# A change to a kernel

A Trainium2 kernel in Tile. Each change is traced through the code before it is run; then its result is given, and at the end why.

## The inputs

The reference program's inputs, by name, type and shape:

~~~text
L0_attn_hidden_states: float32 [2, 1024, 512]
L0_attn_Wq: float32 [512, 1024]
L0_attn_Wk: float32 [512, 1024]
L0_attn_Wv: float32 [512, 2048]
L0_attn_Wg: float32 [512, 2048]
L0_attn_Ws: float32 [512, 1024]
L0_attn_Wo: float32 [2048, 512]
L0_attn_g_norm_weight: float32 [128]
L0_ffn_w_router: float32 [2, 512]
L0_ffn_w_fc: float32 [2, 2048, 512]
L0_ffn_w_proj: float32 [2, 512, 2048]
~~~

## The kernel

This version passes the check below.

~~~python
from contextlib import ExitStack
import concourse.bass as bass
import concourse.tile as tile
from concourse.ap import dram_disjoint_views
from concourse import mybir
from concourse.bass import ts
from concourse.masks import make_identity
from concourse._compat import with_exitstack
F32 = mybir.dt.float32
AF = mybir.ActivationFunctionType
ALU = mybir.AluOpType
AX = mybir.AxisListType
P = 128
B, T, D = 2, 1024, 512
NT = B * T // P
NBLK = B * T // 512
DC = D // P
NE, HID = 2, 2048
HQ = 512
NHQ = HID // HQ
H, DK, DV, M = 16, 64, 128, 64
HG = 4
NG = H // HG
NPR = HG // 2
NC = T // P
EPS = 1e-5
PASSES = (4, 4, 4, 2, 2, 1)
NPASS = len(PASSES)
STARTS = [P * sum(PASSES[:j]) for j in range(NPASS)]
NSLOT = P * sum(PASSES)
REGION = NSLOT + P
ROW = D + 4
NOTOK = 1 << 20
GROUPS = (4, 4, 4, 2, 1, 1)
@with_exitstack
def tile_macaron(
    ctx: ExitStack,
    tc: tile.TileContext,
    x_in: bass.AP,
    w_fc: bass.AP,
    w_proj: bass.AP,
    w_router: bass.AP,
    w_q: bass.AP,
    w_ks: bass.AP,
    w_v: bass.AP,
    w_g: bass.AP,
    w_o: bass.AP,
    g_norm: bass.AP,
    out: bass.AP,
):
    nc = tc.nc
    PSUM = bass.MemoryType.PSUM
    const = ctx.enter_context(tc.tile_pool(name="const", bufs=1))
    xpool = ctx.enter_context(tc.tile_pool(name="xres", bufs=1))
    xtp = ctx.enter_context(tc.tile_pool(name="xnT", bufs=NBLK))
    wpool = ctx.enter_context(tc.tile_pool(name="weights", bufs=7))
    work = ctx.enter_context(tc.tile_pool(name="work", bufs=2))
    small = ctx.enter_context(tc.tile_pool(name="small", bufs=3))
    ps2 = ctx.enter_context(tc.tile_pool(name="ps2", bufs=2, space=PSUM))
    ps1 = ctx.enter_context(tc.tile_pool(name="ps1", bufs=1, space=PSUM))
    rows = xpool.tile([P, NT, ROW], F32, tag="x", name="x")
    x = [rows[:, i, 0:D] for i in range(NT)]
    for i in range(NT):
        nc.sync.dma_start(out=x[i], in_=x_in[i])
    ident = const.tile([P, P], F32, tag="ident", name="ident")
    make_identity(nc, ident)
    ones = const.tile([P, P], F32, tag="ones", name="ones")
    nc.gpsimd.memset(ones, 1.0)
    causal = const.tile([P, NPR, P], F32, tag="causal", name="causal")
    for h in range(NPR):
        nc.gpsimd.affine_select(
            out=causal[:, h, :],
            in_=ones,
            pattern=[[1, P]],
            compare_op=ALU.is_ge,
            fill=0.0,
            base=0,
            channel_multiplier=-1,
        )
    eps = const.tile([P, 1], F32, tag="eps", name="eps")
    nc.gpsimd.memset(eps, EPS)
    strict = const.tile([P, P], F32, tag="strict", name="strict")
    nc.gpsimd.tensor_tensor(strict, causal[:, 0, :], ident, ALU.subtract)
    wr = const.tile([P, DC, NE], F32, tag="wr", name="wr")
    nc.sync.dma_start(out=wr.rearrange("p c e -> p (c e)"), in_=w_router)
    wdif = const.tile([P, DC], F32, tag="wdif", name="wdif")
    nc.vector.tensor_tensor(wdif, wr[:, :, 0], wr[:, :, 1], ALU.subtract)
    wd = const.tile([P, D], F32, tag="wd", name="wd")
    wdp = ps1.tile([P, D], F32, tag="st", name="wdp")
    for dc in range(DC):
        dg = small.tile([P, P], F32, tag="dg", name=f"dg{dc}", bufs=2)
        nc.vector.tensor_scalar(dg, ident, wdif[:, dc : dc + 1], None, ALU.mult)
        nc.tensor.matmul(wdp[:, ts(dc, P)], lhsT=ones, rhs=dg, start=True, stop=True)
    nc.scalar.copy(wd, wdp)
    toki = const.tile([P, NT], mybir.dt.int32, tag="toki", name="toki")
    nc.gpsimd.iota(toki, pattern=[[P, NT]], base=0, channel_multiplier=1)
    tokid = const.tile([P, NT], F32, tag="tokid", name="tokid")
    nc.gpsimd.tensor_copy(tokid, toki)
    tili = const.tile([P, NT], mybir.dt.int32, tag="tili", name="tili")
    nc.gpsimd.iota(tili, pattern=[[P, NT]], base=0, channel_multiplier=0)
    tile0 = const.tile([P, NT], F32, tag="tile0", name="tile0")
    nc.gpsimd.tensor_copy(tile0, tili)
    zero16 = const.tile([P, NT], F32, tag="zero16", name="zero16")
    nc.gpsimd.memset(zero16, 0.0)
    caps = const.tile([P, NPASS], F32, tag="caps", name="caps")
    starts = const.tile([P, NPASS], F32, tag="starts", name="starts")
    least = const.tile([P, 5], F32, tag="least", name="least")
    for j in range(NPASS):
        nc.gpsimd.memset(caps[:, j : j + 1], float(PASSES[j]))
        nc.gpsimd.memset(starts[:, j : j + 1], float(STARTS[j] // P))
    for j, v in enumerate((4, 8, 12, 2, 4)):
        nc.gpsimd.memset(least[:, j : j + 1], float(v))
    nc.gpsimd.tensor_copy(
        rows[:, :, ROW - 1 : ROW].bitcast(mybir.dt.int32), toki.unsqueeze(2)
    )
    blank = const.tile([P, ROW], F32, tag="blank", name="blank")
    nc.gpsimd.memset(blank[:, 0 : ROW - 1], 0.0)
    nc.gpsimd.memset(blank[:, ROW - 1 : ROW].bitcast(mybir.dt.int32), NOTOK)
    gn = const.tile([P, 1], F32, tag="gn", name="gn")
    nc.sync.dma_start(out=gn, in_=g_norm)
    gnh = const.tile([P, 1], F32, tag="gnh", name="gnh")
    nc.vector.tensor_scalar(gnh, gn, 0.5, None, ALU.mult)
    sk_st, sv_st = [], []
    for b in range(B):
        sk = const.tile([P, NPR, 2 * M], F32, tag=f"sk{b}", name=f"sk{b}")
        sv = const.tile([P, NPR, 2 * DV], F32, tag=f"sv{b}", name=f"sv{b}")
        nc.gpsimd.memset(sk, 0.0)
        nc.gpsimd.memset(sv, 0.0)
        sk_st.append(sk)
        sv_st.append(sv)
    xs = tc.dram_tile([NE * REGION, ROW], F32, name="xs")
    xs_views = dram_disjoint_views(xs, NT + NE)
    x1 = tc.dram_tile([NT * P, D], F32, name="x1")
    x1_views = dram_disjoint_views(x1, NSLOT // P)
    out_views = dram_disjoint_views(out.rearrange("n p d -> (n p) d"), NSLOT // P)
    def load_w(src, name):
        t = wpool.tile([P, src.shape[1]], F32, tag="w", name=name)
        nc.sync.dma_start(out=t, in_=src)
        return t
    def norm_stats(blk, ph):
        mv = small.tile([P, 4, 2], F32, tag="mv", name=f"mv{ph}_{blk}")
        for j in range(4):
            st = small.tile([P, 6], F32, tag="bnst", name=f"bnst{ph}_{blk}_{j}")
            nc.vector.bn_stats(st, x[blk * 4 + j])
            nc.vector.bn_aggr(mv[:, j, :], st)
        rstd = small.tile([P, 4], F32, tag="rstd", name=f"rstd{ph}_{blk}")
        nc.scalar.activation(rstd, mv[:, :, 1], AF.Sqrt, bias=eps)
        nc.vector.reciprocal(rstd, rstd)
        return mv, rstd
    def layernorm_T(blk, ph):
        mv, rstd = norm_stats(blk, ph)
        xT = xtp.tile([P, DC, 512], F32, tag="xnT", name=f"xnT{ph}_{blk}")
        for j in range(4):
            xn = work.tile([P, D], F32, tag="og", name=f"xn{ph}_{blk}_{j}")
            nc.vector.tensor_scalar(
                xn, x[blk * 4 + j], mv[:, j, 0:1], rstd[:, j : j + 1],
                ALU.subtract, ALU.mult,
            )
            tp = ps1.tile([P, DC, P], F32, tag="tr", name=f"lt{ph}_{blk}_{j}")
            for dc in range(DC):
                nc.tensor.transpose(tp[:, dc, :], xn[:, ts(dc, P)], ident)
            nc.scalar.copy(xT[:, :, ts(j, P)], tp)
        return xT
    A_TAGS = ("kET", "v", "sg", "msk")
    OP_TAGS = ((ps2, "at"), (ps2, "at"), (ps1, "ok"), (ps1, "ov"))
    def small_t(shape, tag, name, dt=F32, bufs=2):
        return small.tile(shape, dt, tag=tag, name=name, bufs=bufs)
    def sort_tokens(ph):
        V = nc.vector
        e1 = small_t([P, NT], "e1", f"e1{ph}")
        run = small_t([P, NT], "run", f"run{ph}")
        before = small_t([P, NT], "bef", f"bef{ph}")
        pos = small_t([P, NT], "pos", f"pos{ph}", mybir.dt.int32)
        i0 = 0
        for n in GROUPS:
            g = slice(i0, i0 + n)
            nm = f"{ph}_{i0}"
            for i in range(i0, i0 + n):
                st = small.tile([P, 6], F32, tag="bnst", name=f"bnst{ph}_{i}")
                nc.vector.bn_stats(st, x[i])
                nc.vector.bn_aggr(rows[:, i, D : D + 2], st)
                prod = work.tile([P, D], F32, tag="oT", name=f"pr{ph}_{i}")
                nc.vector.scalar_tensor_tensor(
                    prod, x[i], rows[:, i, D : D + 1], wd, ALU.subtract, ALU.mult,
                    accum_out=rows[:, i, D + 2 : D + 3],
                )
            V.tensor_scalar(e1[:, g].unsqueeze(2), rows[:, g, D + 2 : D + 3], 0.0, None, ALU.is_lt)
            rstd = rows[:, g, D + 1 : D + 2]
            nc.scalar.activation(rstd, rstd, AF.Sqrt, bias=eps)
            V.reciprocal(rstd, rstd)
            V.tensor_tensor_scan(
                run[:, g], e1[:, g], zero16[:, 0:n],
                run[:, i0 - 1 : i0] if i0 else 0.0, ALU.add, ALU.add,
            )
            V.tensor_tensor(before[:, g], run[:, g], e1[:, g], ALU.subtract)
            rp = ps1.tile([P, NT], F32, tag="st", name=f"rp{nm}")
            nc.tensor.matmul(rp[:, 0:n], lhsT=strict, rhs=e1[:, g], start=True, stop=False)
            nc.tensor.matmul(rp[:, 0:n], lhsT=ones, rhs=before[:, g], start=False, stop=True)
            if i0 + n == NT:
                total = ps1.tile([P, 1], F32, tag="ok", name=f"n1{ph}")
                nc.tensor.matmul(total, lhsT=ones, rhs=run[:, NT - 1 : NT], start=True, stop=True)
            r0 = small_t([P, n], "r0", f"r0{nm}")
            r1 = small_t([P, n], "r1", f"r1{nm}")
            V.tensor_tensor(r0, tokid[:, g], rp[:, 0:n], ALU.subtract)
            V.scalar_tensor_tensor(r1, rp[:, 0:n], float(REGION), r0, ALU.add, ALU.subtract)
            V.tensor_tensor(r1, r1, e1[:, g], ALU.mult)
            V.tensor_tensor(pos[:, g], r0, r1, ALU.add)
            for i in range(i0, i0 + n):
                nc.gpsimd.indirect_dma_start(
                    out=xs_views[i][:, :],
                    out_offset=bass.IndirectOffsetOnAxis(ap=pos[:, i : i + 1], axis=0),
                    in_=rows[:, i, :],
                    in_offset=None,
                )
            i0 += n
        n1 = small_t([P, 1], "n1", f"n1s{ph}")
        V.tensor_copy(n1, total)
        tab = small_t([P, 2 + 2 * NPASS], "tab", f"tab{ph}", mybir.dt.int32)
        V.tensor_scalar(tab[:, 0:1], n1, -1.0, float(NT * P), ALU.mult, ALU.add)
        V.tensor_scalar(tab[:, 1:2], n1, float(REGION), None, ALU.add)
        k0 = small_t([P, 1], "k0", f"k0{ph}")
        lt = small_t([P, NT], "lt", f"lt{ph}")
        V.tensor_scalar(lt, tile0, n1, float(NT * P), ALU.add, ALU.is_lt)
        V.tensor_reduce(k0, lt, AX.X, ALU.add)
        tk = small_t([P, NPASS], "tk", f"tk{ph}")
        q = small_t([P, 1], "q", f"q{ph}")
        V.tensor_scalar(tk[:, 0:3], least[:, 0:3], k0, None, ALU.is_le)
        V.tensor_reduce(q, tk[:, 0:3], AX.X, ALU.add)
        V.scalar_tensor_tensor(k0, q, -4.0, k0, ALU.mult, ALU.add)
        V.tensor_scalar(tk[:, 3:5], least[:, 3:5], k0, None, ALU.is_le)
        V.tensor_reduce(q, tk[:, 3:5], AX.X, ALU.add)
        V.scalar_tensor_tensor(tk[:, 5:6], q, -2.0, k0, ALU.mult, ALU.add)
        V.tensor_scalar(tab[:, 2 : 2 + NPASS], tk, -1.0, 1.0, ALU.mult, ALU.add)
        own = small_t([P, NPASS], "own", f"own{ph}")
        f0 = small_t([P, NPASS], "f0", f"f0{ph}")
        f1 = small_t([P, NPASS], "f1", f"f1{ph}")
        V.tensor_tensor(f1, tk, caps, ALU.mult)
        V.tensor_tensor_scan(own, f1, zero16[:, 0:NPASS], 0.0, ALU.add, ALU.add)
        V.tensor_tensor(f0, own, f1, ALU.subtract)
        V.tensor_tensor(f1, starts, f0, ALU.subtract)
        V.tensor_scalar(f1, f1, float(REGION // P), None, ALU.add)
        V.tensor_tensor(f0, f0, f1, ALU.subtract)
        V.tensor_tensor(f0, f0, tk, ALU.mult)
        V.tensor_tensor(f0, f0, f1, ALU.add)
        V.tensor_scalar(tab[:, 2 + NPASS :], f0, float(P), None, ALU.mult)
        ld = nc.sync.value_load
        for e in range(NE):
            end = ld(tab[0:1, e : e + 1], min_val=e * REGION, max_val=e * REGION + NT * P)
            for t in range(1 + e):
                nc.sync.dma_start(
                    out=xs_views[NT + e][bass.ds(end + t * P, P), :], in_=blank
                )
        first = [
            ld(tab[0:1, 2 + NPASS + j : 3 + NPASS + j], min_val=0, max_val=NE * REGION - PASSES[j] * P)
            for j in range(NPASS)
        ]
        ex = [ld(tab[0:1, 2 + j : 3 + j], min_val=0, max_val=1) for j in range(NPASS)]
        return first, ex
    def ffn(ph, views):
        first, ex = sort_tokens(ph)
        def load_tokens(ps):
            n = PASSES[ps]
            raw = xtp.tile([P, n, ROW], F32, tag="xnT", name=f"xs{ph}_{ps}")
            nc.sync.dma_start(
                out=raw, in_=xs[bass.ds(first[ps], n * P), :].rearrange("(j p) f -> p j f", p=P)
            )
            return raw
        def transpose_tokens(ps, raw):
            n = PASSES[ps]
            mw = small_t([P, n], "mw", f"mw{ph}_{ps}")
            d = small_t([P, n], "d", f"d{ph}_{ps}")
            nc.vector.tensor_tensor(
                d.unsqueeze(2), raw[:, :, D + 1 : D + 2], raw[:, :, D + 2 : D + 3], ALU.mult
            )
            nc.vector.scalar_tensor_tensor(mw, d, -1.0, d, ALU.mult, ALU.min)
            nc.scalar.activation(mw, mw, AF.Exp)
            nc.vector.tensor_scalar(mw, mw, 2.0, 2.0, ALU.mult, ALU.add)
            nc.vector.reciprocal(mw, mw)
            xT = xtp.tile([P, DC, n * P], F32, tag="xnT", name=f"xsT{ph}_{ps}")
            for j in range(n):
                xn = work.tile([P, D], F32, tag="og", name=f"xn{ph}_{ps}_{j}")
                nc.vector.tensor_scalar(
                    xn, raw[:, j, 0:D], raw[:, j, D : D + 1], raw[:, j, D + 1 : D + 2],
                    ALU.subtract, ALU.mult,
                )
                tp = ps1.tile([P, DC, P], F32, tag="tr", name=f"lt{ph}_{ps}_{j}")
                for dc in range(DC):
                    nc.tensor.transpose(tp[:, dc, :], xn[:, ts(dc, P)], ident)
                nc.scalar.copy(xT[:, :, ts(j, P)], tp)
            return xT, mw
        def load_expert(src, e, ck, name):
            t = wpool.tile([P, src.shape[2]], F32, tag="w", name=name)
            nc.sync.dma_start(
                out=t, in_=src[bass.ds(e * NHQ + ck, 1), :, :].rearrange("o p f -> p (o f)")
            )
            return t
        def hidden(ps, ck, xT, wfc):
            n = PASSES[ps] * P
            a = []
            for hc in range(HQ // P):
                nm = f"{ph}_{ps}_{ck}_{hc}"
                hp = ps2.tile([P, n], F32, tag="pj", name=f"hp{nm}")
                for dc in range(DC):
                    nc.tensor.matmul(
                        hp,
                        lhsT=wfc[:, dc * HQ + hc * P : dc * HQ + (hc + 1) * P],
                        rhs=xT[:, dc, :],
                        start=(dc == 0), stop=(dc == DC - 1),
                    )
                r = work.tile([P, n], F32, tag="th", name=f"r{nm}")
                nc.scalar.activation(r, hp, AF.Relu, scale=0.5)
                t = work.tile([P, n], F32, tag="sq", name=f"t{nm}")
                nc.vector.scalar_tensor_tensor(t, hp, 0.5, r, ALU.mult, ALU.add)
                at = work.tile([P, n], F32, tag=A_TAGS[hc], name=f"a{nm}", bufs=3)
                nc.scalar.activation(at, t, AF.Square)
                a.append(at)
            return a
        def project(ps, ck, a, wp, ops, raw, mw):
            for j in range(PASSES[ps]):
                if ck == 0:
                    pool, tag = OP_TAGS[j]
                    ops.append(pool.tile([P, D], F32, tag=tag, name=f"op{ph}_{ps}_{j}"))
                for hc in range(HQ // P):
                    nc.tensor.matmul(
                        ops[j], lhsT=a[hc][:, ts(j, P)], rhs=wp[:, ts(hc, D)],
                        start=(ck == 0 and hc == 0), stop=(ck == NHQ - 1 and hc == HQ // P - 1),
                    )
                if ck == NHQ - 1:
                    y = raw[:, j, 0:D]
                    nc.vector.scalar_tensor_tensor(
                        y, ops[j], mw[:, j : j + 1], y, ALU.mult, ALU.add
                    )
                    tok = raw[:, j, ROW - 1 : ROW].bitcast(mybir.dt.int32)
                    nc.gpsimd.indirect_dma_start(
                        out=views[STARTS[ps] // P + j],
                        out_offset=bass.IndirectOffsetOnAxis(ap=tok, axis=0),
                        in_=y,
                        in_offset=None,
                        bounds_check=NT * P - 1,
                        oob_is_err=False,
                    )
        raw = load_tokens(0)
        xT, mw = transpose_tokens(0, raw)
        pending = None
        for ps in range(NPASS):
            ops = []
            for ck in range(NHQ):
                wfc = load_expert(w_fc, ex[ps], ck, f"wfc{ph}_{ps}_{ck}")
                wp = load_expert(w_proj, ex[ps], ck, f"wp{ph}_{ps}_{ck}")
                if ck == 1 and ps + 1 < NPASS:
                    raw_next = load_tokens(ps + 1)
                a = hidden(ps, ck, xT, wfc)
                if ck == NHQ - 1 and ps + 1 < NPASS:
                    xT_next, mw_next = transpose_tokens(ps + 1, raw_next)
                if pending is not None:
                    project(*pending)
                pending = (ps, ck, a, wp, ops, raw, mw)
            raw, xT, mw = raw_next, xT_next, mw_next
        project(*pending)
    class Unit:
        pass
    def attention(ph):
        xT = []
        for blk in range(NBLK):
            for j in range(4):
                i = blk * 4 + j
                dma = nc.scalar if blk == 0 else nc.gpsimd
                dma.dma_start(out=x[i], in_=x1[ts(i, P), :])
            xT.append(layernorm_T(blk, ph))
        weights = {}
        def group_weights(g):
            if g not in weights:
                wq = wpool.tile([P, DC * HG * DK], F32, tag="wq", name=f"wq{g}", bufs=2)
                nc.sync.dma_start(out=wq, in_=w_q[g])
                weights[g] = (
                    load_w(w_ks[g], f"wks{g}"), wq, load_w(w_v[g], f"wv{g}"),
                    load_w(w_g[g], f"wg{g}"), load_w(w_o[g], f"wo{g}"),
                )
            return weights[g]
        def project_tokens(u, w, name):
            pj = ps2.tile([P, 512], F32, tag="pj", name=f"{name}{u.nm}")
            for dc in range(DC):
                nc.tensor.matmul(
                    pj, lhsT=xT[u.blk][:, dc, ts(u.c % 4, P)], rhs=w[:, ts(dc, 512)],
                    start=(dc == 0), stop=(dc == DC - 1),
                )
            return pj
        def keys_slots(u):
            pj = project_tokens(u, u.wks, "pks")
            u.k = work.tile([P, HG * DK], F32, tag="k", name=f"k{u.nm}")
            nc.scalar.copy(u.k, pj[:, 0 : HG * DK])
            u.E = work.tile([P, HG * M], F32, tag="E", name=f"E{u.nm}", bufs=3)
            nc.vector.tensor_scalar(u.E, pj[:, HG * DK :], -32.0, 32.0, ALU.max, ALU.min)
            nc.scalar.activation(u.E, u.E, AF.Exp)
        def values(u):
            pj = project_tokens(u, u.wv, "pv")
            u.v = work.tile([P, HG * DV], F32, tag="v", name=f"v{u.nm}", bufs=3)
            nc.scalar.copy(u.v, pj)
        def gates(u):
            pj = project_tokens(u, u.wg, "pg")
            th = work.tile([P, HG * DV], F32, tag="th", name=f"th{u.nm}")
            nc.scalar.activation(th, pj, AF.Tanh, scale=0.5)
            u.sg = work.tile([P, HG * DV], F32, tag="sg", name=f"sg{u.nm}", bufs=3)
            nc.vector.scalar_tensor_tensor(u.sg, th, 1.0, pj, ALU.add, ALU.mult)
        def queries(u, prev):
            if u.c % 4:
                u.qT = prev.qT
                return
            u.qT = work.tile([P, NPR, 512], F32, tag="qT", name=f"qT{u.nm}")
            for pr in range(NPR):
                pj = ps2.tile([P, 512], F32, tag="pj", name=f"pq{u.nm}_{pr}")
                for dc in range(DC):
                    c0 = dc * HG * DK + pr * P
                    nc.tensor.matmul(
                        pj, lhsT=u.wq[:, c0 : c0 + P], rhs=xT[u.blk][:, dc, :],
                        start=(dc == 0), stop=(dc == DC - 1),
                    )
                nc.scalar.mul(u.qT[:, pr, :], pj, DK ** -0.5)
        def transpose_keys_slots(u):
            tp = ps1.tile([P, 2 * NPR, P], F32, tag="tr", name=f"tk{u.nm}")
            for pr in range(NPR):
                nc.tensor.transpose(tp[:, pr, :], u.k[:, ts(pr, P)], ident)
                nc.tensor.transpose(tp[:, NPR + pr, :], u.E[:, ts(pr, P)], ident)
            u.kET = work.tile([P, 2 * NPR, P], F32, tag="kET", name=f"kET{u.nm}", bufs=3)
            nc.scalar.copy(u.kET, tp)
        def masked_products(u, name, lT, rT):
            m = work.tile([P, HG, P], F32, tag="msk", name=f"{name}{u.nm}", bufs=3)
            for j in range(2):
                r = slice(j * 64, (j + 1) * 64)
                pp = ps2.tile([P, NPR, P], F32, tag="at", name=f"{name}p{u.nm}_{j}")
                for pr in range(NPR):
                    nc.tensor.matmul(
                        pp[:, pr, :], lhsT=lT[r, pr, :], rhs=rT[r, pr, :],
                        start=True, stop=True,
                    )
                nc.vector.tensor_tensor(m[:, ts(j, NPR), :], pp, causal[:, 0:NPR, :], ALU.mult)
            return m
        def scores(u):
            u.A = masked_products(
                u, "A", u.kET[:, 0:NPR, :], u.qT[:, :, ts(u.c % 4, P)]
            )
        def running_sum(u, prev):
            if u.c == 1:
                u.acc = prev.E
            elif u.c > 1:
                u.acc = work.tile([P, HG * M], F32, tag="acc", name=f"acc{u.nm}")
                nc.gpsimd.tensor_tensor(u.acc, prev.acc, prev.E, ALU.add)
            cp = ps1.tile([P, HG * M], F32, tag="st", name=f"cp{u.nm}")
            nc.tensor.matmul(cp, lhsT=causal[:, 0, :], rhs=u.E, start=True, stop=(u.c == 0))
            if u.c:
                nc.tensor.matmul(cp, lhsT=ones, rhs=u.acc, start=False, stop=True)
            u.rC = work.tile([P, HG, M], F32, tag="rC", name=f"rC{u.nm}")
            nc.vector.reciprocal(u.rC, cp.rearrange("p (h m) -> p h m", h=HG))
        def slot_scores(u):
            op = ps1.tile([P, HG, M], F32, tag="ok", name=f"ok{u.nm}")
            for pr in range(NPR):
                if u.c:
                    nc.tensor.matmul(
                        op[:, 2 * pr : 2 * pr + 2, :].rearrange("p h m -> p (h m)"),
                        lhsT=u.qT[:, pr, ts(u.c % 4, P)], rhs=sk_st[u.b][:, pr, :],
                        start=True, stop=False,
                    )
                for h in (2 * pr, 2 * pr + 1):
                    nc.tensor.matmul(
                        op[:, h, :], lhsT=u.A[:, h % 2 * NPR + pr, :], rhs=u.E[:, ts(h, M)],
                        start=(u.c == 0), stop=(u.c == 0 or h % 2 == 1),
                    )
            s = work.tile([P, HG, M], F32, tag="e", name=f"e{u.nm}")
            nc.vector.tensor_tensor(s, op, u.rC, ALU.mult)
            mx = small.tile([P, HG, 1], F32, tag="mx", name=f"mx{u.nm}")
            nc.vector.tensor_reduce(mx, s, AX.X, ALU.max)
            nc.vector.tensor_tensor(s, s, mx.to_broadcast([P, HG, M]), ALU.subtract)
            nc.scalar.activation(s, s, AF.Exp)
            u.rs = small.tile([P, HG, 1], F32, tag="rs", name=f"rs{u.nm}")
            nc.vector.tensor_reduce(u.rs, s, AX.X, ALU.add)
            nc.vector.reciprocal(u.rs, u.rs)
            nc.vector.tensor_tensor(s, s, u.rC, ALU.mult)
            u.u = s
        def update_key_state(u):
            if u.c == NC - 1:
                return
            sp = ps1.tile([P, NPR, 2 * M], F32, tag="st", name=f"skp{u.nm}")
            for pr in range(NPR):
                nc.tensor.matmul(
                    sp[:, pr, :], lhsT=u.k[:, ts(pr, P)], rhs=u.E[:, ts(pr, P)],
                    start=True, stop=True,
                )
            for j in range(2):
                r, m = slice(j * DK, (j + 1) * DK), ts(j, M)
                st = sk_st[u.b][r, :, m]
                if u.c == 0:
                    nc.vector.tensor_copy(st, sp[r, :, m])
                else:
                    nc.vector.tensor_tensor(st, sp[r, :, m], st, ALU.add)
        def transpose_u(u):
            tp = ps1.tile([P, NPR, P], F32, tag="tr", name=f"tu{u.nm}")
            for pr in range(NPR):
                nc.tensor.transpose(
                    tp[:, pr, :], u.u[:, 2 * pr : 2 * pr + 2, :].rearrange("p h m -> p (h m)"), ident
                )
            u.uT = work.tile([P, NPR, P], F32, tag="uT", name=f"uT{u.nm}")
            nc.scalar.copy(u.uT, tp)
        def slot_weights(u):
            u.Bm = masked_products(u, "B", u.kET[:, NPR:, :], u.uT)
        def outputs(u):
            op = ps1.tile([P, HG, DV], F32, tag="ov", name=f"ov{u.nm}")
            for pr in range(NPR):
                if u.c:
                    nc.tensor.matmul(
                        op[:, 2 * pr : 2 * pr + 2, :].rearrange("p h v -> p (h v)"),
                        lhsT=u.uT[:, pr, :], rhs=sv_st[u.b][:, pr, :],
                        start=True, stop=False,
                    )
                for h in (2 * pr, 2 * pr + 1):
                    nc.tensor.matmul(
                        op[:, h, :], lhsT=u.Bm[:, h % 2 * NPR + pr, :], rhs=u.v[:, ts(h, DV)],
                        start=(u.c == 0), stop=(u.c == 0 or h % 2 == 1),
                    )
            sq = work.tile([P, HG, DV], F32, tag="sq", name=f"sq{u.nm}")
            nc.scalar.activation(sq, op, AF.Square)
            ms = small.tile([P, HG, 1], F32, tag="ms", name=f"ms{u.nm}")
            nc.vector.tensor_reduce(ms, sq, AX.X, ALU.add)
            nc.vector.tensor_tensor(ms, ms, u.rs, ALU.mult)
            nc.vector.tensor_tensor(ms, ms, u.rs, ALU.mult)
            nc.scalar.activation(ms, ms, AF.Sqrt, bias=eps, scale=1.0 / DV)
            nc.vector.reciprocal(ms, ms)
            nc.vector.tensor_tensor(ms, ms, u.rs, ALU.mult)
            sg = u.sg.rearrange("p (h v) -> p h v", h=HG)
            nc.gpsimd.tensor_tensor(sg, sg, ms.to_broadcast([P, HG, DV]), ALU.mult)
            u.og = work.tile([P, HG, DV], F32, tag="og", name=f"og{u.nm}")
            nc.vector.tensor_tensor(u.og, op, sg, ALU.mult)
        def update_value_state(u):
            if u.c == NC - 1:
                return
            sp = ps1.tile([P, NPR, 2 * DV], F32, tag="st", name=f"svp{u.nm}")
            for pr in range(NPR):
                nc.tensor.matmul(
                    sp[:, pr, :], lhsT=u.E[:, ts(pr, P)], rhs=u.v[:, ts(pr, 2 * DV)],
                    start=True, stop=True,
                )
            for j in range(2):
                r, v = slice(j * M, (j + 1) * M), ts(j, DV)
                st = sv_st[u.b][r, :, v]
                if u.c == 0:
                    nc.vector.tensor_copy(st, sp[r, :, v])
                else:
                    nc.vector.tensor_tensor(st, sp[r, :, v], st, ALU.add)
        def transpose_out(u):
            tp = ps1.tile([P, HG, P], F32, tag="tr", name=f"to{u.nm}")
            for h in range(HG):
                nc.tensor.transpose(tp[:, h, :], u.og[:, h, :], ident)
            u.oT = work.tile([P, HG, P], F32, tag="oT", name=f"oT{u.nm}")
            nc.scalar.activation(u.oT, tp, AF.Copy, scale=gnh)
        def project_out(u):
            pj = ps2.tile([P, D], F32, tag="pj", name=f"po{u.nm}")
            for h in range(HG):
                nc.tensor.matmul(
                    pj, lhsT=u.oT[:, h, :], rhs=u.wo[:, ts(h, D)],
                    start=(h == 0), stop=(h == HG - 1),
                )
            nc.vector.tensor_tensor(x[u.i], pj, x[u.i], ALU.add)
        units = []
        for g in range(NG):
            for b in range(B):
                for c in range(NC):
                    u = Unit()
                    u.g, u.b, u.c = g, b, c
                    u.i = b * NC + c
                    u.blk = u.i // 4
                    u.nm = f"_{g}_{u.i}"
                    units.append(u)
        n = len(units)
        for i in range(n + 2):
            cur = units[i] if i < n else None
            mid = units[i - 1] if 1 <= i <= n else None
            old = units[i - 2] if i >= 2 else None
            if mid:
                slot_scores(mid)
            if cur:
                cur.wks, cur.wq, cur.wv, cur.wg, cur.wo = group_weights(cur.g)
                keys_slots(cur)
            if old:
                transpose_out(old)
            if cur:
                values(cur)
            if old:
                project_out(old)
            if mid:
                transpose_u(mid)
                update_key_state(mid)
            if cur:
                gates(cur)
                transpose_keys_slots(cur)
                queries(cur, mid)
            if mid:
                slot_weights(mid)
            if cur:
                running_sum(cur, mid)
                scores(cur)
            if mid:
                outputs(mid)
                update_value_state(mid)
    ffn(0, x1_views)
    attention(1)
    ffn(2, out_views)
def kernel(**inputs):
    import numpy as np
    import concourse.bacc as bacc
    from concourse.bass_utils import run_bass_kernel_spmd
    a = {k.removeprefix("L0_"): np.asarray(v) for k, v in inputs.items()}
    def columns(w, per):
        return w.reshape(DC, P, -1, per).transpose(2, 1, 0, 3)
    fc = a["ffn_w_fc"].reshape(NE, NHQ, HQ, DC, P).transpose(0, 1, 4, 3, 2)
    proj = a["ffn_w_proj"].reshape(NE, D, NHQ, HQ // P, P).transpose(0, 2, 4, 3, 1)
    ks = np.concatenate(
        [columns(a["attn_Wk"], HG * DK), columns(a["attn_Ws"], HG * M)], axis=3
    )
    laid = {
        "x": a["attn_hidden_states"].reshape(NT, P, D),
        "w_fc": fc.reshape(NE * NHQ, P, DC * HQ),
        "w_proj": proj.reshape(NE * NHQ, P, HQ // P * D),
        "w_router": a["ffn_w_router"].reshape(NE, DC, P).transpose(2, 1, 0).reshape(P, DC * NE),
        "w_q": columns(a["attn_Wq"], HG * DK).reshape(NG, P, -1),
        "w_ks": ks.reshape(NG, P, -1),
        "w_v": columns(a["attn_Wv"], HG * DV).reshape(NG, P, -1),
        "w_g": columns(a["attn_Wg"], HG * DV).reshape(NG, P, -1),
        "w_o": a["attn_Wo"].reshape(NG, HG, DV, D).transpose(0, 2, 1, 3).reshape(NG, P, -1),
        "g_norm": a["attn_g_norm_weight"].reshape(P, 1),
    }
    nc = bacc.Bacc("TRN2", target_bir_lowering=False, num_devices=1)
    arrays, args = {}, []
    for name, v in laid.items():
        v = np.ascontiguousarray(v)
        arrays[f"in_{name}_dram"] = v
        args.append(
            nc.dram_tensor(f"in_{name}_dram", v.shape, mybir.dt.from_np(v.dtype), kind="ExternalInput").ap()
        )
    args.append(nc.dram_tensor("out_0_dram", (NT, P, D), F32, kind="ExternalOutput").ap())
    with tile.TileContext(nc) as tc:
        tile_macaron(tc, *args)
    r = run_bass_kernel_spmd(nc, [arrays], core_ids=[0])
    return r.results[0]["out_0_dram"].reshape(B, T, D)
~~~

## The check

Each version is built for the chip and then run in the instruction-level simulator with its race detector on. The run must end, and the outputs must be finite and agree with the reference within bounds. A version can fail by a data race, a semaphore race, a deadlock, NaN or inf, wrong values, a read of memory that it has not written, or a refusal by the build. The simulator fills memory that was never written with NaN and refuses most reads of bytes that still belong to an earlier tile. Tile gives a tile its slot at its first write; tiles of one tag take their slots in the order in which the code first writes them, while other ready work may be reordered; a deadlock over slots is found when the kernel is built. The race detector takes semaphore waits and drains, with what follows from them, as order. Queue order serves between TensorE's matmuls and transposes, except in the row-tile case below; on another engine it does not order a compute instruction's write after an earlier compute instruction's read, whatever the distance. It also counts as data races, when nothing orders them, two engines on one PSUM bank and 32-partition quadrant, reads included; two matmuls from different row tiles of one tiling mode into one bank and quadrant; and two Pool instructions in which different Q7 cores both read or both write the same 16 partitions, the cores being counted from each operand's start partition. A wait on an engine's compute instruction covers its earlier compute instructions. Most reads of SBUF or PSUM bytes last written under another tensor's name are refused, padding included.

## Change 1, to the kernel above

~~~diff
--- before.py
+++ after.py
@@ -24,14 +24,13 @@
 NPR = HG // 2
 NC = T // P
 EPS = 1e-5
-PASSES = (4, 4, 4, 2, 2, 1)
-NPASS = len(PASSES)
-STARTS = [P * sum(PASSES[:j]) for j in range(NPASS)]
-NSLOT = P * sum(PASSES)
+NSLOT = 17 * P
 REGION = NSLOT + P
 ROW = D + 4
 NOTOK = 1 << 20
-GROUPS = (4, 4, 4, 2, 1, 1)
+FIRST = ((2, 4, 4, 4, 2, 1), (4, 4, 4, 2, 2), 1)
+LAST = ((4, 4, 4, 2, 2, 1), (4, 4, 4, 2, 1, 1), 2)
+NPASS = 6
 @with_exitstack
 def tile_macaron(
     ctx: ExitStack,
@@ -60,8 +59,13 @@
     ps1 = ctx.enter_context(tc.tile_pool(name="ps1", bufs=1, space=PSUM))
     rows = xpool.tile([P, NT, ROW], F32, tag="x", name="x")
     x = [rows[:, i, 0:D] for i in range(NT)]
+    wrow = wpool.tile([P, P, DC, NE], F32, tag="wq", name="wrow", bufs=2)
+    nc.scalar.dma_start(
+        out=wrow.rearrange("p q c e -> p (q c e)"),
+        in_=w_router.rearrange("q f -> (q f)").unsqueeze(0).to_broadcast([P, P * DC * NE]),
+    )
     for i in range(NT):
-        nc.sync.dma_start(out=x[i], in_=x_in[i])
+        (nc.scalar if 0 < i < 4 else nc.sync).dma_start(out=x[i], in_=x_in[i])
     ident = const.tile([P, P], F32, tag="ident", name="ident")
     make_identity(nc, ident)
     ones = const.tile([P, P], F32, tag="ones", name="ones")
@@ -81,17 +85,12 @@
     nc.gpsimd.memset(eps, EPS)
     strict = const.tile([P, P], F32, tag="strict", name="strict")
     nc.gpsimd.tensor_tensor(strict, causal[:, 0, :], ident, ALU.subtract)
-    wr = const.tile([P, DC, NE], F32, tag="wr", name="wr")
-    nc.sync.dma_start(out=wr.rearrange("p c e -> p (c e)"), in_=w_router)
-    wdif = const.tile([P, DC], F32, tag="wdif", name="wdif")
-    nc.vector.tensor_tensor(wdif, wr[:, :, 0], wr[:, :, 1], ALU.subtract)
-    wd = const.tile([P, D], F32, tag="wd", name="wd")
-    wdp = ps1.tile([P, D], F32, tag="st", name="wdp")
-    for dc in range(DC):
-        dg = small.tile([P, P], F32, tag="dg", name=f"dg{dc}", bufs=2)
-        nc.vector.tensor_scalar(dg, ident, wdif[:, dc : dc + 1], None, ALU.mult)
-        nc.tensor.matmul(wdp[:, ts(dc, P)], lhsT=ones, rhs=dg, start=True, stop=True)
-    nc.scalar.copy(wd, wdp)
+    wd = const.tile([P, DC, P], F32, tag="wd", name="wd")
+    nc.vector.tensor_tensor(
+        wd, wrow[:, :, :, 0].rearrange("p q c -> p c q"),
+        wrow[:, :, :, 1].rearrange("p q c -> p c q"), ALU.subtract,
+    )
+    wd = wd.rearrange("p c q -> p (c q)")
     toki = const.tile([P, NT], mybir.dt.int32, tag="toki", name="toki")
     nc.gpsimd.iota(toki, pattern=[[P, NT]], base=0, channel_multiplier=1)
     tokid = const.tile([P, NT], F32, tag="tokid", name="tokid")
@@ -102,14 +101,6 @@
     nc.gpsimd.tensor_copy(tile0, tili)
     zero16 = const.tile([P, NT], F32, tag="zero16", name="zero16")
     nc.gpsimd.memset(zero16, 0.0)
-    caps = const.tile([P, NPASS], F32, tag="caps", name="caps")
-    starts = const.tile([P, NPASS], F32, tag="starts", name="starts")
-    least = const.tile([P, 5], F32, tag="least", name="least")
-    for j in range(NPASS):
-        nc.gpsimd.memset(caps[:, j : j + 1], float(PASSES[j]))
-        nc.gpsimd.memset(starts[:, j : j + 1], float(STARTS[j] // P))
-    for j, v in enumerate((4, 8, 12, 2, 4)):
-        nc.gpsimd.memset(least[:, j : j + 1], float(v))
     nc.gpsimd.tensor_copy(
         rows[:, :, ROW - 1 : ROW].bitcast(mybir.dt.int32), toki.unsqueeze(2)
     )
@@ -137,26 +128,21 @@
         t = wpool.tile([P, src.shape[1]], F32, tag="w", name=name)
         nc.sync.dma_start(out=t, in_=src)
         return t
-    def norm_stats(blk, ph):
-        mv = small.tile([P, 4, 2], F32, tag="mv", name=f"mv{ph}_{blk}")
-        for j in range(4):
-            st = small.tile([P, 6], F32, tag="bnst", name=f"bnst{ph}_{blk}_{j}")
-            nc.vector.bn_stats(st, x[blk * 4 + j])
-            nc.vector.bn_aggr(mv[:, j, :], st)
-        rstd = small.tile([P, 4], F32, tag="rstd", name=f"rstd{ph}_{blk}")
-        nc.scalar.activation(rstd, mv[:, :, 1], AF.Sqrt, bias=eps)
-        nc.vector.reciprocal(rstd, rstd)
-        return mv, rstd
     def layernorm_T(blk, ph):
-        mv, rstd = norm_stats(blk, ph)
         xT = xtp.tile([P, DC, 512], F32, tag="xnT", name=f"xnT{ph}_{blk}")
         for j in range(4):
-            xn = work.tile([P, D], F32, tag="og", name=f"xn{ph}_{blk}_{j}")
-            nc.vector.tensor_scalar(
-                xn, x[blk * 4 + j], mv[:, j, 0:1], rstd[:, j : j + 1],
-                ALU.subtract, ALU.mult,
-            )
-            tp = ps1.tile([P, DC, P], F32, tag="tr", name=f"lt{ph}_{blk}_{j}")
+            nm = f"{ph}_{blk}_{j}"
+            i = blk * 4 + j
+            st = small.tile([P, 6], F32, tag="bnst", name=f"bnst{nm}")
+            nc.vector.bn_stats(st, x[i])
+            mv = small.tile([P, 2], F32, tag="mv", name=f"mv{nm}")
+            nc.vector.bn_aggr(mv, st)
+            rstd = small.tile([P, 1], F32, tag="rstd", name=f"rstd{nm}")
+            nc.scalar.activation(rstd, mv[:, 1:2], AF.Sqrt, bias=eps)
+            nc.vector.reciprocal(rstd, rstd)
+            xn = work.tile([P, D], F32, tag="og", name=f"xn{nm}")
+            nc.vector.tensor_scalar(xn, x[i], mv[:, 0:1], rstd, ALU.subtract, ALU.mult)
+            tp = ps1.tile([P, DC, P], F32, tag="tr", name=f"lt{nm}")
             for dc in range(DC):
                 nc.tensor.transpose(tp[:, dc, :], xn[:, ts(dc, P)], ident)
             nc.scalar.copy(xT[:, :, ts(j, P)], tp)
@@ -165,29 +151,48 @@
     OP_TAGS = ((ps2, "at"), (ps2, "at"), (ps1, "ok"), (ps1, "ov"))
     def small_t(shape, tag, name, dt=F32, bufs=2):
         return small.tile(shape, dt, tag=tag, name=name, bufs=bufs)
-    def sort_tokens(ph):
-        V = nc.vector
-        e1 = small_t([P, NT], "e1", f"e1{ph}")
-        run = small_t([P, NT], "run", f"run{ph}")
-        before = small_t([P, NT], "bef", f"bef{ph}")
-        pos = small_t([P, NT], "pos", f"pos{ph}", mybir.dt.int32)
-        i0 = 0
-        for n in GROUPS:
+    def load_expert(src, e, ck, name):
+        t = wpool.tile([P, src.shape[2]], F32, tag="w", name=name)
+        nc.sync.dma_start(
+            out=t, in_=src[bass.ds(e * NHQ + ck, 1), :, :].rearrange("o p f -> p (o f)")
+        )
+        return t
+    class Mixture:
+        def __init__(self, ph, plan):
+            self.ph = ph
+            self.passes, self.groups, self.lead = plan
+            self.starts = [sum(self.passes[:j]) for j in range(NPASS)]
+            self.e1 = small_t([P, NT], "e1", f"e1{ph}")
+            self.run = small_t([P, NT], "run", f"run{ph}")
+            self.before = small_t([P, NT], "bef", f"bef{ph}")
+            self.pos = small_t([P, NT], "pos", f"pos{ph}", mybir.dt.int32)
+            self.own = small_t([P, NPASS], "own", f"own{ph}")
+            self.seen = self.ranked = self.done = 0
+        def feed(self):
+            V, i = nc.vector, self.seen
+            nm = f"{self.ph}_{i}"
+            st = small.tile([P, 6], F32, tag="bnst", name=f"bnst{nm}")
+            V.bn_stats(st, x[i])
+            V.bn_aggr(rows[:, i, D : D + 2], st)
+            prod = work.tile([P, D], F32, tag="prod", name=f"pr{nm}", bufs=1)
+            V.scalar_tensor_tensor(
+                prod, x[i], rows[:, i, D : D + 1], wd, ALU.subtract, ALU.mult,
+                accum_out=rows[:, i, D + 2 : D + 3],
+            )
+            self.seen += 1
+            if self.seen == self.ranked + self.groups[self.done]:
+                self.rank(self.groups[self.done])
+                self.done += 1
+                if self.done == self.lead:
+                    self.lead_pass()
+                elif self.done == len(self.groups):
+                    self.rest()
+        def rank(self, n):
+            V, ph, e1, run, before = nc.vector, self.ph, self.e1, self.run, self.before
+            i0 = self.ranked
             g = slice(i0, i0 + n)
             nm = f"{ph}_{i0}"
-            for i in range(i0, i0 + n):
-                st = small.tile([P, 6], F32, tag="bnst", name=f"bnst{ph}_{i}")
-                nc.vector.bn_stats(st, x[i])
-                nc.vector.bn_aggr(rows[:, i, D : D + 2], st)
-                prod = work.tile([P, D], F32, tag="oT", name=f"pr{ph}_{i}")
-                nc.vector.scalar_tensor_tensor(
-                    prod, x[i], rows[:, i, D : D + 1], wd, ALU.subtract, ALU.mult,
-                    accum_out=rows[:, i, D + 2 : D + 3],
-                )
             V.tensor_scalar(e1[:, g].unsqueeze(2), rows[:, g, D + 2 : D + 3], 0.0, None, ALU.is_lt)
-            rstd = rows[:, g, D + 1 : D + 2]
-            nc.scalar.activation(rstd, rstd, AF.Sqrt, bias=eps)
-            V.reciprocal(rstd, rstd)
             V.tensor_tensor_scan(
                 run[:, g], e1[:, g], zero16[:, 0:n],
                 run[:, i0 - 1 : i0] if i0 else 0.0, ALU.add, ALU.add,
@@ -196,75 +201,102 @@
             rp = ps1.tile([P, NT], F32, tag="st", name=f"rp{nm}")
             nc.tensor.matmul(rp[:, 0:n], lhsT=strict, rhs=e1[:, g], start=True, stop=False)
             nc.tensor.matmul(rp[:, 0:n], lhsT=ones, rhs=before[:, g], start=False, stop=True)
-            if i0 + n == NT:
-                total = ps1.tile([P, 1], F32, tag="ok", name=f"n1{ph}")
-                nc.tensor.matmul(total, lhsT=ones, rhs=run[:, NT - 1 : NT], start=True, stop=True)
             r0 = small_t([P, n], "r0", f"r0{nm}")
             r1 = small_t([P, n], "r1", f"r1{nm}")
             V.tensor_tensor(r0, tokid[:, g], rp[:, 0:n], ALU.subtract)
             V.scalar_tensor_tensor(r1, rp[:, 0:n], float(REGION), r0, ALU.add, ALU.subtract)
             V.tensor_tensor(r1, r1, e1[:, g], ALU.mult)
-            V.tensor_tensor(pos[:, g], r0, r1, ALU.add)
+            V.tensor_tensor(self.pos[:, g], r0, r1, ALU.add)
+            rstd = rows[:, g, D + 1 : D + 2]
+            nc.scalar.activation(rstd, rstd, AF.Sqrt, bias=eps)
+            V.reciprocal(rstd, rstd)
             for i in range(i0, i0 + n):
                 nc.gpsimd.indirect_dma_start(
                     out=xs_views[i][:, :],
-                    out_offset=bass.IndirectOffsetOnAxis(ap=pos[:, i : i + 1], axis=0),
+                    out_offset=bass.IndirectOffsetOnAxis(ap=self.pos[:, i : i + 1], axis=0),
                     in_=rows[:, i, :],
                     in_offset=None,
                 )
-            i0 += n
-        n1 = small_t([P, 1], "n1", f"n1s{ph}")
-        V.tensor_copy(n1, total)
-        tab = small_t([P, 2 + 2 * NPASS], "tab", f"tab{ph}", mybir.dt.int32)
-        V.tensor_scalar(tab[:, 0:1], n1, -1.0, float(NT * P), ALU.mult, ALU.add)
-        V.tensor_scalar(tab[:, 1:2], n1, float(REGION), None, ALU.add)
-        k0 = small_t([P, 1], "k0", f"k0{ph}")
-        lt = small_t([P, NT], "lt", f"lt{ph}")
-        V.tensor_scalar(lt, tile0, n1, float(NT * P), ALU.add, ALU.is_lt)
-        V.tensor_reduce(k0, lt, AX.X, ALU.add)
-        tk = small_t([P, NPASS], "tk", f"tk{ph}")
-        q = small_t([P, 1], "q", f"q{ph}")
-        V.tensor_scalar(tk[:, 0:3], least[:, 0:3], k0, None, ALU.is_le)
-        V.tensor_reduce(q, tk[:, 0:3], AX.X, ALU.add)
-        V.scalar_tensor_tensor(k0, q, -4.0, k0, ALU.mult, ALU.add)
-        V.tensor_scalar(tk[:, 3:5], least[:, 3:5], k0, None, ALU.is_le)
-        V.tensor_reduce(q, tk[:, 3:5], AX.X, ALU.add)
-        V.scalar_tensor_tensor(tk[:, 5:6], q, -2.0, k0, ALU.mult, ALU.add)
-        V.tensor_scalar(tab[:, 2 : 2 + NPASS], tk, -1.0, 1.0, ALU.mult, ALU.add)
-        own = small_t([P, NPASS], "own", f"own{ph}")
-        f0 = small_t([P, NPASS], "f0", f"f0{ph}")
-        f1 = small_t([P, NPASS], "f1", f"f1{ph}")
-        V.tensor_tensor(f1, tk, caps, ALU.mult)
-        V.tensor_tensor_scan(own, f1, zero16[:, 0:NPASS], 0.0, ALU.add, ALU.add)
-        V.tensor_tensor(f0, own, f1, ALU.subtract)
-        V.tensor_tensor(f1, starts, f0, ALU.subtract)
-        V.tensor_scalar(f1, f1, float(REGION // P), None, ALU.add)
-        V.tensor_tensor(f0, f0, f1, ALU.subtract)
-        V.tensor_tensor(f0, f0, tk, ALU.mult)
-        V.tensor_tensor(f0, f0, f1, ALU.add)
-        V.tensor_scalar(tab[:, 2 + NPASS :], f0, float(P), None, ALU.mult)
-        ld = nc.sync.value_load
-        for e in range(NE):
-            end = ld(tab[0:1, e : e + 1], min_val=e * REGION, max_val=e * REGION + NT * P)
-            for t in range(1 + e):
-                nc.sync.dma_start(
-                    out=xs_views[NT + e][bass.ds(end + t * P, P), :], in_=blank
-                )
-        first = [
-            ld(tab[0:1, 2 + NPASS + j : 3 + NPASS + j], min_val=0, max_val=NE * REGION - PASSES[j] * P)
-            for j in range(NPASS)
-        ]
-        ex = [ld(tab[0:1, 2 + j : 3 + j], min_val=0, max_val=1) for j in range(NPASS)]
-        return first, ex
-    def ffn(ph, views):
-        first, ex = sort_tokens(ph)
-        def load_tokens(ps):
-            n = PASSES[ps]
-            raw = xtp.tile([P, n, ROW], F32, tag="xnT", name=f"xs{ph}_{ps}")
+            self.ranked += n
+        def count(self, name):
+            total = ps1.tile([P, 1], F32, tag="ok", name=f"{name}p{self.ph}")
+            n = self.ranked
+            nc.tensor.matmul(total, lhsT=ones, rhs=self.run[:, n - 1 : n], start=True, stop=True)
+            return total
+        def lead_pass(self):
+            V, ph, own = nc.vector, self.ph, self.own
+            half = self.passes[0] * P
+            total = self.count("nl")
+            tab = small_t([P, 2], "ltab", f"ltab{ph}", mybir.dt.int32)
+            V.tensor_scalar(own[:, 0:1], total, float(half), None, ALU.is_lt)
+            V.tensor_scalar(tab[:, 0:1], total, float(half), None, ALU.is_ge)
+            V.tensor_scalar(tab[:, 1:2], total, float(half), float(REGION), ALU.is_ge, ALU.mult)
+            ld = nc.sync.value_load
+            self.ex = [ld(tab[0:1, 0:1], min_val=0, max_val=1)]
+            self.first = [ld(tab[0:1, 1:2], min_val=0, max_val=REGION)]
+            self.wfc0 = load_expert(w_fc, self.ex[0], 0, f"wfc{ph}_0_0")
+            self.raw0 = self.load_tokens(0)
+        def load_tokens(self, ps):
+            n = self.passes[ps]
+            raw = xtp.tile([P, n, ROW], F32, tag="xnT", name=f"xs{self.ph}_{ps}")
             nc.sync.dma_start(
-                out=raw, in_=xs[bass.ds(first[ps], n * P), :].rearrange("(j p) f -> p j f", p=P)
+                out=raw,
+                in_=xs[bass.ds(self.first[ps], n * P), :].rearrange("(j p) f -> p j f", p=P),
             )
             return raw
+        def rest(self):
+            V, ph, own = nc.vector, self.ph, self.own
+            n1 = small_t([P, 1], "n1", f"n1s{ph}")
+            V.tensor_copy(n1, self.count("n1"))
+            tab = small_t([P, 2 + 2 * NPASS], "tab", f"tab{ph}", mybir.dt.int32)
+            V.tensor_scalar(tab[:, 0:1], n1, -1.0, float(NT * P), ALU.mult, ALU.add)
+            V.tensor_scalar(tab[:, 1:2], n1, float(REGION), None, ALU.add)
+            k = small_t([P, NPASS], "k", f"k{ph}")
+            lt = small_t([P, NT], "lt", f"lt{ph}")
+            V.tensor_scalar(lt, tile0, n1, float(NT * P), ALU.add, ALU.is_lt)
+            V.tensor_reduce(k[:, 0:1], lt, AX.X, ALU.add)
+            for j, cap in enumerate(self.passes):
+                if j:
+                    V.tensor_scalar(own[:, j : j + 1], k[:, j - 1 : j], float(cap), None, ALU.is_ge)
+                if j < NPASS - 1:
+                    V.scalar_tensor_tensor(
+                        k[:, j + 1 : j + 2] if j else k[:, 0:1], own[:, j : j + 1], -float(cap),
+                        k[:, max(j - 1, 0) : max(j, 1)], ALU.mult, ALU.add,
+                    )
+            f0 = small_t([P, 1], "f0", f"f0{ph}")
+            f1 = small_t([P, 1], "f1", f"f1{ph}")
+            f = small_t([P, NPASS], "f", f"f{ph}")
+            V.tensor_scalar(f0, own[:, 0:1], float(self.passes[0] * P), None, ALU.mult)
+            for j in range(1, NPASS):
+                start = float(self.starts[j] * P + REGION)
+                V.tensor_scalar(f1, f0, -1.0, start, ALU.mult, ALU.add)
+                V.scalar_tensor_tensor(f[:, j : j + 1], f0, 2.0, own[:, j : j + 1], ALU.mult, ALU.mult)
+                V.scalar_tensor_tensor(
+                    f[:, j : j + 1], own[:, j : j + 1], -start, f[:, j : j + 1], ALU.mult, ALU.add
+                )
+                V.tensor_tensor(f[:, j : j + 1], f[:, j : j + 1], f1, ALU.add)
+                if j < NPASS - 1:
+                    V.scalar_tensor_tensor(
+                        f0, own[:, j : j + 1], float(self.passes[j] * P), f0, ALU.mult, ALU.add
+                    )
+            V.tensor_scalar(tab[:, 2 : 2 + NPASS], own, -1.0, 1.0, ALU.mult, ALU.add)
+            V.tensor_copy(tab[:, 3 + NPASS :], f[:, 1:])
+            ld = nc.sync.value_load
+            for e in range(NE):
+                end = ld(tab[0:1, e : e + 1], min_val=e * REGION, max_val=e * REGION + NT * P)
+                for t in range(1 + e):
+                    nc.sync.dma_start(
+                        out=xs_views[NT + e][bass.ds(end + t * P, P), :], in_=blank
+                    )
+            for j in range(1, NPASS):
+                self.first.append(ld(
+                    tab[0:1, 2 + NPASS + j : 3 + NPASS + j],
+                    min_val=0, max_val=NE * REGION - self.passes[j] * P,
+                ))
+                self.ex.append(ld(tab[0:1, 2 + j : 3 + j], min_val=0, max_val=1))
+    def ffn(m, views, feed_rest):
+        ph, PASSES = m.ph, m.passes
+        first, ex = m.first, m.ex
         def transpose_tokens(ps, raw):
             n = PASSES[ps]
             mw = small_t([P, n], "mw", f"mw{ph}_{ps}")
@@ -288,12 +320,6 @@
                     nc.tensor.transpose(tp[:, dc, :], xn[:, ts(dc, P)], ident)
                 nc.scalar.copy(xT[:, :, ts(j, P)], tp)
             return xT, mw
-        def load_expert(src, e, ck, name):
-            t = wpool.tile([P, src.shape[2]], F32, tag="w", name=name)
-            nc.sync.dma_start(
-                out=t, in_=src[bass.ds(e * NHQ + ck, 1), :, :].rearrange("o p f -> p (o f)")
-            )
-            return t
         def hidden(ps, ck, xT, wfc):
             n = PASSES[ps] * P
             a = []
@@ -332,23 +358,27 @@
                     )
                     tok = raw[:, j, ROW - 1 : ROW].bitcast(mybir.dt.int32)
                     nc.gpsimd.indirect_dma_start(
-                        out=views[STARTS[ps] // P + j],
+                        out=views[m.starts[ps] + j],
                         out_offset=bass.IndirectOffsetOnAxis(ap=tok, axis=0),
                         in_=y,
                         in_offset=None,
                         bounds_check=NT * P - 1,
                         oob_is_err=False,
                     )
-        raw = load_tokens(0)
-        xT, mw = transpose_tokens(0, raw)
         pending = None
         for ps in range(NPASS):
             ops = []
             for ck in range(NHQ):
-                wfc = load_expert(w_fc, ex[ps], ck, f"wfc{ph}_{ps}_{ck}")
+                if ps == 0 and ck == 0:
+                    wfc, raw = m.wfc0, m.raw0
+                    xT, mw = transpose_tokens(0, raw)
+                    while feed_rest and m.seen < NT:
+                        m.feed()
+                else:
+                    wfc = load_expert(w_fc, ex[ps], ck, f"wfc{ph}_{ps}_{ck}")
                 wp = load_expert(w_proj, ex[ps], ck, f"wp{ph}_{ps}_{ck}")
                 if ck == 1 and ps + 1 < NPASS:
-                    raw_next = load_tokens(ps + 1)
+                    raw_next = m.load_tokens(ps + 1)
                 a = hidden(ps, ck, xT, wfc)
                 if ck == NHQ - 1 and ps + 1 < NPASS:
                     xT_next, mw_next = transpose_tokens(ps + 1, raw_next)
@@ -359,12 +389,12 @@
         project(*pending)
     class Unit:
         pass
-    def attention(ph):
+    def attention(ph, then):
         xT = []
         for blk in range(NBLK):
             for j in range(4):
                 i = blk * 4 + j
-                dma = nc.scalar if blk == 0 else nc.gpsimd
+                dma = nc.scalar if blk == 0 else nc.sync
                 dma.dma_start(out=x[i], in_=x1[ts(i, P), :])
             xT.append(layernorm_T(blk, ph))
         weights = {}
@@ -559,6 +589,8 @@
                     start=(h == 0), stop=(h == HG - 1),
                 )
             nc.vector.tensor_tensor(x[u.i], pj, x[u.i], ALU.add)
+            if u.g == NG - 1:
+                then.feed()
         units = []
         for g in range(NG):
             for b in range(B):
@@ -600,9 +632,13 @@
             if mid:
                 outputs(mid)
                 update_value_state(mid)
-    ffn(0, x1_views)
-    attention(1)
-    ffn(2, out_views)
+    first_mixture = Mixture(0, FIRST)
+    last_mixture = Mixture(2, LAST)
+    for i in range(FIRST[1][0]):
+        first_mixture.feed()
+    ffn(first_mixture, x1_views, True)
+    attention(1, last_mixture)
+    ffn(last_mixture, out_views, False)
 def kernel(**inputs):
     import numpy as np
     import concourse.bacc as bacc
~~~

### Trace

1. The diff in order.
- Constants: `PASSES`, `STARTS` and `GROUPS` become plans `FIRST` and `LAST`; `NSLOT = 17 * P`.
- Router row: `wrow` under wpool tag "wq"; `wd` comes from one subtraction; `wr`, `wdif`, `dg`, `wdp` go.
- `caps`, `starts`, `least` go.
- `layernorm_T`: per-tile statistics, tags "bnst", "mv", "rstd".
- `Mixture`: `feed`, `rank`, `lead_pass`, `load_tokens`, `rest`; small tags "own", "ltab", "k", "f0", "f1", "f"; work tag "prod"; PSUM tags "st", "ok".
- `ffn` takes `m`, with `wfc0` and `raw0` loaded early.
- `attention`: x1 loads move from gpsimd to sync, and `then.feed()` runs in the last group.
- The driver at the end builds two mixtures.

2. Plans. Sums are 2+4+4+4+2+1 = 17 and 4+4+4+2+2+1 = 17. Groups sum to 4+4+4+2+2 = 16 and 4+4+4+2+1+1 = 16. Both match `NSLOT` and NT.

3. `wrow` is 128*4*2*4 = 4096 bytes, equal to wq (1024*4). Element (q, c, e) comes from `w_router[q, c*2+e]`. The rearranged views give wd[c, q] = w0 - w1 at feature c*128+q, the same order as x. The DMA writes all of it before the subtraction reads it. Both operands start at partition 0. Closed.

4. Space in bytes per partition.
- rows 33024, xnT 4*8256 = 33024, w 7*8192 = 57344, wq 8192: 131584.
- const: sk and sv 6144, ident, ones and strict 1536, causal 1024, wd 2048, blank padded 2080, small ones about 420: about 13250.
- work: og, th, sq, oT 16384; kET, v, sg, msk 24576; qT 8192; k, acc, rC, e, uT 10240; E 3072; prod 2048: 64512.
- small: about 2050.

The total is about 211400. The Trainium skill's SBUF page gives about 208 KiB usable, 212992. It fits, narrowly.

5. Lead pass of FIRST: 4 tiles, 512 tokens, `half` = 256. If total < 256, expert 0 has more than 256 tokens, own[0] = 1, and rows 0..255 are filled. Otherwise expert 1 fills REGION..REGION+255. For LAST, 1024 tokens and half = 512 give the same split. Are the rows loaded by `raw0` all written? The scatters of the ranked groups precede the load, and the region's first `half` rows are theirs. Later scatters land further on. Closed. `tab` columns 0 and 1 are both written before `ld`.

6. Could `raw0` deadlock in attention, where xT[0..3] hold all four xnT slots? Feed number 8 comes in `project_out` of unit 7 of the last group, in the loop trip where cur is unit 9. Blocks 0 and 1 are used by units 0..7, whose projections are traced earlier, so xT[0] is already free of later readers. `wfc0` takes a "w" slot of group 2, whose last reader is behind. Closed for both tags.

7. PSUM tag "ok" in `count`: the call comes after `slot_scores(mid)`, whose tile is fully read before the next first write. The "st" tile of `rank` is read by `r0` and `r1` before the next one. TensorE writes and VectorE reads are ordered by the tile dependencies. No cycle is seen.

8. `rest`, table of owned passes, run by hand. k is a fresh [P, 6] tile:
`V.tensor_reduce(k[:, 0:1], lt, AX.X, ALU.add)` writes column 0.
The loop writes `k[:, j + 1 : j + 2] if j else k[:, 0:1]` and takes `k[:, max(j - 1, 0) : max(j, 1)]`; own reads `k[:, j - 1 : j]`.
- j=0: writes k[0] from k[0] and own[0]. own[0] was written in `lead_pass`.
- j=1: own[1] reads k[0]. The update writes column j+1 = 2, from k[0].
- j=2: own[2] reads `k[:, 1:2]`. The update writes column 3, from k[1:2].
- j=3: own[3] reads k[2]; writes column 4 from k[2].
- j=4: own[4] reads k[3]; writes column 5 from k[3].
- j=5: own[5] reads k[4]; no update.

9. Who writes column 1 of k? The writes are to columns 0, 0, 2, 3, 4, 5. The conditional redirects only j=0, so nothing targets column 1. Could another tile supply it? The tag is "k" in pool `small`; the "k" of `keys_slots` is in pool `work`, and the reading name here is k0 in any case. No memset touches it. The j=2 comparison therefore reads 4 bytes per partition that were never written under this name. The read runs for every input, in the first mixture, on all partitions.

10. Could this show first as NaN or wrong values instead? The bytes are read before any output exists, as the in0 operand of a VectorE `tensor_scalar` and then as in1 of the k[3] update. If the fill alone were followed, k[3] and then k[5] would be NaN and the ownership chain broken. The first event is still the unwritten read.

11. Remaining places. The start formula gives f = 2*f0*own - start*own + start - f0: f0 for own=1 and start - f0 for own=0, which is right. tab column 2+NPASS is neither written nor read, since loads start at j=1. `tab[:, 3 + NPASS :]` has five columns and `f[:, 1:]` has five. The x1 loads on sync depend on the scatter writes of x1 as before. The WAR on `x[i]` with the scatters is tracked.

12. Weighing: space and early-slot concerns close. The one fault found is certain on every schedule: column 1 of k in `rest` is read at j=2 without a writer. The forecast is a read of never-written memory in the first mixture, before any output.

Verdict before the run: it reads memory that it has not written, or goes out of bounds (chance of passing: 3 in 100).

### Result

The version read memory that it had not written, or went out of bounds.

~~~text
RuntimeError: Attempt to read data for sbuf tensor k0_411 (id: 88) accessed memory that's uninitialized
~~~

## Trying a fix

Step 9 found this fault: `k0_411` is the tile `k{ph}` of mixture 0, 411 and id 88 likely being build numbers. The remainder after pass j has to stand in column j, where both reads expect it, so the destination alone changes.

~~~diff
--- before.py
+++ after.py
@@ -261,5 +261,5 @@
                 if j < NPASS - 1:
                     V.scalar_tensor_tensor(
-                        k[:, j + 1 : j + 2] if j else k[:, 0:1], own[:, j : j + 1], -float(cap),
+                        k[:, j : j + 1], own[:, j : j + 1], -float(cap),
                         k[:, max(j - 1, 0) : max(j, 1)], ALU.mult, ALU.add,
                     )
~~~

Columns 0 to 4 of `k` are now written in turn, each before `own` reads it, and column 5 is never read. With 16 tiles of expert 0 the first plan leaves 14, 10, 6, 2, 0. No tile, tag or byte is added. The remaining risk is a second fault in the early lead pass, such as a race or a wrong row start, that the unwritten read hid; the slot and row counts speak against one. Chance of passing: 85 in 100.

The patched version passed the check.

The run confirms that the unwritten read is gone and that the early lead pass behind it holds in the simulator; the patched version was not run on a chip. The patch cures the fault: each remainder stands where the next pass reads it, which also mends the skipped subtractions. It gives up nothing of the change. The code shows no other place to mend.

## Why change 1 failed

The deciding rule, that a read needs earlier written bytes, comes from the check. Before the change these lines kept the count in a one-column `k0`, reduced whole and updated in place, so every read had a writer.

On a chip (not run) column 1 would hold leftover bytes and own[2] would follow them, which chooses the expert and the rows of a pass. That is real harm, by the code's arithmetic.

The trace in hindsight. The forecast was right, by the right cause. Steps 8 and 9 decided it, and their list of write columns recounts correctly. Step 10's spread to k[3] and k[5] also holds. Step 4's sum recounts to 211392 against 212992.

The failing run settles that the build accepts the space and finds no slot deadlock, since it reached the simulator. The pass of the patched version, which leaves the early loads and feeds of steps 5 to 7 unchanged, clears them for the simulator only. Step 8 did not remark that the chain skips subtractions, for example pass 2's before own[3].

To carry over. When a running scalar is spread over columns of a fresh tile with conditional or offset indices, list the columns written and the columns read for every trip, and match each read to an earlier write.
